# Expert-FFN row layout with tail zeroing moved to sync-queue DMAs, and a reordered hand-over from the expert FFN into the second attention

A Trainium2 kernel in raw Bass, reviewed for correctness before it was run.

## The reference

~~~python
import numpy as np
import jax
import jax.numpy as jnp
def _softmax(x, axis=-1):
    return jax.nn.softmax(x, axis=axis)
def _gelu(x):
    return jax.nn.gelu(x, approximate=True)
def _silu(x):
    return jax.nn.silu(x)
def _sigmoid(x):
    return jax.nn.sigmoid(x)
def _layernorm(x, axis=-1, eps=1e-05):
    m = jnp.mean(x, axis=axis, keepdims=True)
    v = jnp.var(x, axis=axis, keepdims=True)
    return (x - m) / jnp.sqrt(v + eps)
def _scatter_add(tgt, idx, src, axis=0):
    return tgt.at[idx].add(src)
def _segment_sum(src, seg, n):
    return jax.ops.segment_sum(src, seg, n)
kernel_name = 'mk_xattn_ffn_d2_seqx_r8_992da3'
def setup_inputs(seed: int=0):
    np.random.seed(seed)
    _w = jnp.asarray
    def _rec_inputs():
        import jax
        import jax.numpy as jnp
        _rk = jax.random.key(seed)
        x = 7.22e-05 + 1 * jax.random.normal(jax.random.fold_in(_rk, 1), (128, 64, 128), jnp.float32)
        _lenS = 64 - jax.random.randint(jax.random.fold_in(_rk, 7), (128,), 0, max(1, 64 // 4) + 1, jnp.int32)
        _lenS2 = 64 - jax.random.randint(jax.random.fold_in(_rk, 8), (128,), 0, max(1, 64 // 4) + 1, jnp.int32)
        _ctx_1024P = jax.random.normal(jax.random.fold_in(_rk, 11), (128, 16, 128), jnp.float32)
        _ctx_1024c = jax.random.dirichlet(jax.random.fold_in(_rk, 511), 0.3 * jnp.ones((16,), jnp.float32), (128, 64))
        _ctx_1024t = jnp.einsum('bsk,bkd->bsd', _ctx_1024c, _ctx_1024P)
        _ctx_1024t = _ctx_1024t * jax.lax.rsqrt(jnp.mean(jnp.square(_ctx_1024t)) + 1e-12) * 0.953939
        ctx_1024 = 4.13588e-05 + 0.999923 * (_ctx_1024t + 0.3 * jax.random.normal(jax.random.fold_in(_rk, 611), (128, 64, 128), jnp.float32))
        itok_BxS2_0_2047 = jax.random.randint(jax.random.fold_in(_rk, 12), (128, 64), 0, 256, jnp.int32)
        _validS = jnp.arange(64)[None, :] < _lenS[:, None]
        _validS2 = jnp.arange(64)[None, :] < _lenS2[:, None]
        _causal = jnp.tril(jnp.ones((64, 64), dtype=bool))
        mask_SxS2_bk1 = jnp.broadcast_to(_validS2[0:1, :], (64, 64))
        mask_BxS2_bf0 = jnp.logical_not(jnp.ones((128, 64), dtype=bool))
        return (x, ctx_1024, itok_BxS2_0_2047, mask_SxS2_bk1, mask_BxS2_bf0)
    x, ctx_1024, itok_BxS2_0_2047, mask_SxS2_bk1, mask_BxS2_bf0 = _rec_inputs()
    def _L0_xattn_setup():
        import jax, jax.numpy as jnp
        import numpy as np
        DIM = 128
        HEADS = 16
        HEAD_DIM = DIM // HEADS
        SCALE = HEAD_DIM ** (-0.5)
        key = jax.random.key(seed)
        ks = jax.random.split(key, 13)
        B, Nq, Nk = (4, 256, 256)
        s = DIM ** (-0.5)
        return {'query': jax.random.normal(ks[0], (B, Nq, DIM), jnp.float32), 'key': jax.random.normal(ks[1], (B, Nk, DIM), jnp.float32), 'value': jax.random.normal(ks[2], (B, Nk, DIM), jnp.float32), 'qpos': jax.random.randint(ks[3], (B, Nq), 0, Nq), 'kpos': jax.random.randint(ks[4], (B, Nk), 0, Nk), 'Wq': jax.random.normal(ks[5], (DIM, DIM), jnp.float32) * s, 'bq': jnp.zeros((DIM,), jnp.float32), 'Wk': jax.random.normal(ks[6], (DIM, DIM), jnp.float32) * s, 'bk': jnp.zeros((DIM,), jnp.float32), 'Wv': jax.random.normal(ks[7], (DIM, DIM), jnp.float32) * s, 'bv': jnp.zeros((DIM,), jnp.float32), 'Wo': jax.random.normal(ks[8], (DIM, DIM), jnp.float32) * s, 'bo': jnp.zeros((DIM,), jnp.float32)}
    _L0_xattn_all = _L0_xattn_setup()
    _L0_xattn_in = {k: v for k, v in _L0_xattn_all.items() if k in ('Wq', 'bq', 'Wk', 'bk', 'Wv', 'bv', 'Wo', 'bo')}
    del _L0_xattn_all
    def _L0_ffn_setup():
        import jax, jax.numpy as jnp
        import numpy as np
        TOP_K = 2
        key = jax.random.key(seed)
        k1, k2, k3, k4 = jax.random.split(key, 4)
        B, T, C, E = (4, 256, 128, 8)
        x = jax.random.normal(k1, (B, T, C), dtype=jnp.float32)
        Wg = jax.random.normal(k2, (C, E), dtype=jnp.float32) * 0.02
        W1 = jax.random.normal(k3, (E, C, 4 * C), dtype=jnp.float32) * 0.02
        W2 = jax.random.normal(k4, (E, 4 * C, C), dtype=jnp.float32) * 0.02
        return {'x': x, 'Wg': Wg, 'W1': W1, 'W2': W2}
    _L0_ffn_all = _L0_ffn_setup()
    _L0_ffn_in = {k: v for k, v in _L0_ffn_all.items() if k in ('Wg', 'W1', 'W2')}
    del _L0_ffn_all
    def _L1_xattn_setup():
        import jax, jax.numpy as jnp
        import numpy as np
        B, T, D, H = (2, 256, 128, 16)
        DK = D // H
        SCALE = 1.0 / float(np.sqrt(DK))
        key0 = jax.random.key(seed)
        ks = jax.random.split(key0, 12)
        std = 0.02
        inp = {'query': jax.random.normal(ks[0], (B, T, D), jnp.float32), 'key': jax.random.normal(ks[1], (B, T, D), jnp.float32), 'value': jax.random.normal(ks[2], (B, T, D), jnp.float32), 'Wq': jax.random.normal(ks[3], (D, D), jnp.float32) * std, 'bq': jnp.zeros((D,), jnp.float32), 'Wk': jax.random.normal(ks[4], (D, D), jnp.float32) * std, 'bk': jnp.zeros((D,), jnp.float32), 'Wv': jax.random.normal(ks[5], (D, D), jnp.float32) * std, 'bv': jnp.zeros((D,), jnp.float32), 'Wo': jax.random.normal(ks[6], (D, D), jnp.float32) * std, 'bo': jnp.zeros((D,), jnp.float32), 'attn_mask': jnp.triu(jnp.ones((T, T), jnp.bool_), k=1), 'key_padding_mask': jnp.zeros((B, T), jnp.bool_)}
        return inp
    _L1_xattn_all = _L1_xattn_setup()
    _L1_xattn_in = {k: v for k, v in _L1_xattn_all.items() if k in ('Wq', 'bq', 'Wk', 'bk', 'Wv', 'bv', 'Wo', 'bo')}
    del _L1_xattn_all
    def _L1_ffn_setup():
        import jax, jax.numpy as jnp
        import numpy as np
        import math
        BETA = 0.9
        THRESHOLD = 1.0
        NUM_STEPS = 5
        ALPHA = 2.0
        @jax.custom_vjp
        def spike_fn(u):
            return (u > 0).astype(u.dtype)
        def _spike_fwd(u):
            return (spike_fn(u), u)
        def _spike_bwd(u, g):
            s = jnp.pi / 2.0 * ALPHA * u
            return (g * (ALPHA / 2.0) / (1.0 + s * s),)
        spike_fn.defvjp(_spike_fwd, _spike_bwd)
        key = jax.random.key(seed)
        k1, k2, k3 = jax.random.split(key, 3)
        n_embd = 128
        x = jax.random.normal(k1, (4, 256, n_embd), dtype=jnp.float32)
        W_fc = jax.random.normal(k2, (4 * n_embd, n_embd), dtype=jnp.float32) / math.sqrt(n_embd)
        W_proj = jax.random.normal(k3, (n_embd, 4 * n_embd), dtype=jnp.float32) / math.sqrt(4 * n_embd)
        return {'x': x, 'W_fc': W_fc, 'W_proj': W_proj}
    _L1_ffn_all = _L1_ffn_setup()
    _L1_ffn_in = {k: v for k, v in _L1_ffn_all.items() if k in ('W_fc', 'W_proj')}
    del _L1_ffn_all
    return {'x': x, 'ctx_1024': ctx_1024, 'itok_BxS2_0_2047': itok_BxS2_0_2047, 'mask_SxS2_bk1': mask_SxS2_bk1, 'mask_BxS2_bf0': mask_BxS2_bf0, 'L0_xattn_Wq': _L0_xattn_in['Wq'], 'L0_xattn_bq': _L0_xattn_in['bq'], 'L0_xattn_Wk': _L0_xattn_in['Wk'], 'L0_xattn_bk': _L0_xattn_in['bk'], 'L0_xattn_Wv': _L0_xattn_in['Wv'], 'L0_xattn_bv': _L0_xattn_in['bv'], 'L0_xattn_Wo': _L0_xattn_in['Wo'], 'L0_xattn_bo': _L0_xattn_in['bo'], 'L0_ffn_Wg': _L0_ffn_in['Wg'], 'L0_ffn_W1': _L0_ffn_in['W1'], 'L0_ffn_W2': _L0_ffn_in['W2'], 'L1_xattn_Wq': _L1_xattn_in['Wq'], 'L1_xattn_bq': _L1_xattn_in['bq'], 'L1_xattn_Wk': _L1_xattn_in['Wk'], 'L1_xattn_bk': _L1_xattn_in['bk'], 'L1_xattn_Wv': _L1_xattn_in['Wv'], 'L1_xattn_bv': _L1_xattn_in['bv'], 'L1_xattn_Wo': _L1_xattn_in['Wo'], 'L1_xattn_bo': _L1_xattn_in['bo'], 'L1_ffn_W_fc': _L1_ffn_in['W_fc'], 'L1_ffn_W_proj': _L1_ffn_in['W_proj']}
def reference(x, ctx_1024, itok_BxS2_0_2047, mask_SxS2_bk1, mask_BxS2_bf0, L0_xattn_Wq, L0_xattn_bq, L0_xattn_Wk, L0_xattn_bk, L0_xattn_Wv, L0_xattn_bv, L0_xattn_Wo, L0_xattn_bo, L0_ffn_Wg, L0_ffn_W1, L0_ffn_W2, L1_xattn_Wq, L1_xattn_bq, L1_xattn_Wk, L1_xattn_bk, L1_xattn_Wv, L1_xattn_bv, L1_xattn_Wo, L1_xattn_bo, L1_ffn_W_fc, L1_ffn_W_proj):
    import jax
    import jax.numpy as jnp
    def _L0_xattn_ref(query, key, value, qpos, kpos, Wq, bq, Wk, bk, Wv, bv, Wo, bo):
        import jax, jax.numpy as jnp
        import numpy as np
        DIM = 128
        HEADS = 16
        HEAD_DIM = DIM // HEADS
        SCALE = HEAD_DIM ** (-0.5)
        B, Nq, C = query.shape
        def split_heads(x):
            return x.reshape(x.shape[0], x.shape[1], HEADS, HEAD_DIM).transpose(0, 2, 1, 3)
        q = split_heads(query @ Wq + bq)
        k = split_heads(key @ Wk + bk)
        v = split_heads(value @ Wv + bv)
        attn = jnp.einsum('bhqd,bhkd->bhqk', q, k) * SCALE
        attn = jax.nn.softmax(attn, axis=-1)
        x = jnp.einsum('bhqk,bhkd->bhqd', attn, v)
        x = x.transpose(0, 2, 1, 3).reshape(B, Nq, C)
        return x @ Wo + bo
    def _L0_ffn_ref(x, Wg, W1, W2):
        import jax, jax.numpy as jnp
        import numpy as np
        TOP_K = 2
        B, T, C = x.shape
        E = W1.shape[0]
        xf = x.reshape(-1, C)
        N = xf.shape[0]
        gate = jax.nn.softmax(xf @ Wg, axis=-1)
        top_w, top_i = jax.lax.top_k(gate, TOP_K)
        top_w = top_w / (top_w.sum(axis=-1, keepdims=True) + 1e-09)
        h = jnp.maximum(jnp.einsum('nc,ecf->nef', xf, W1), 0.0)
        y = jnp.einsum('nef,efc->nec', h, W2)
        comb = jnp.zeros((N, E), dtype=xf.dtype).at[jnp.arange(N)[:, None], top_i].add(top_w)
        out = jnp.einsum('nec,ne->nc', y, comb)
        return out.reshape(B, T, C)
    def _L1_xattn_ref(query, key, value, Wq, bq, Wk, bk, Wv, bv, Wo, bo, attn_mask, key_padding_mask):
        import jax, jax.numpy as jnp
        import numpy as np
        B, T, D, H = (2, 256, 128, 16)
        DK = D // H
        SCALE = 1.0 / float(np.sqrt(DK))
        Bq, Tq, _ = query.shape
        Tk = key.shape[1]
        q = (query @ Wq.T + bq).reshape(Bq, Tq, H, DK)
        k = (key @ Wk.T + bk).reshape(Bq, Tk, H, DK)
        v = (value @ Wv.T + bv).reshape(Bq, Tk, H, DK)
        scores = jnp.einsum('bqhd,bkhd->bhqk', q, k) * jnp.float32(SCALE)
        neg_inf = jnp.float32(-jnp.inf)
        scores = jnp.where(attn_mask[None, None, :, :], neg_inf, scores)
        scores = jnp.where(key_padding_mask[:, None, None, :], neg_inf, scores)
        attn = jax.nn.softmax(scores, axis=-1)
        out = jnp.einsum('bhqk,bkhd->bqhd', attn, v).reshape(Bq, Tq, D)
        return out @ Wo.T + bo
    def _L1_ffn_ref(x, W_fc, W_proj):
        import jax, jax.numpy as jnp
        import numpy as np
        import math
        BETA = 0.9
        THRESHOLD = 1.0
        NUM_STEPS = 5
        ALPHA = 2.0
        @jax.custom_vjp
        def spike_fn(u):
            return (u > 0).astype(u.dtype)
        def _spike_fwd(u):
            return (spike_fn(u), u)
        def _spike_bwd(u, g):
            s = jnp.pi / 2.0 * ALPHA * u
            return (g * (ALPHA / 2.0) / (1.0 + s * s),)
        spike_fn.defvjp(_spike_fwd, _spike_bwd)
        h = jnp.square(jax.nn.relu(jnp.einsum('bsd,fd->bsf', x, W_fc)))
        y = jnp.einsum('bsf,df->bsd', h, W_proj)
        def step(mem, _):
            reset = jax.lax.stop_gradient(spike_fn(mem - THRESHOLD))
            mem_new = BETA * mem + y - reset * THRESHOLD
            spk = spike_fn(mem_new - THRESHOLD)
            return (mem_new, spk)
        mem0 = jnp.zeros_like(y)
        _, spks = jax.lax.scan(step, mem0, None, length=NUM_STEPS)
        return jnp.sum(spks, axis=0) / NUM_STEPS
    x = x + _L0_xattn_ref(_layernorm(x, axis=-1), ctx_1024, ctx_1024, itok_BxS2_0_2047, itok_BxS2_0_2047, L0_xattn_Wq, L0_xattn_bq, L0_xattn_Wk, L0_xattn_bk, L0_xattn_Wv, L0_xattn_bv, L0_xattn_Wo, L0_xattn_bo)
    x = x + _L0_ffn_ref(_layernorm(x, axis=-1), L0_ffn_Wg, L0_ffn_W1, L0_ffn_W2)
    x = x + _L1_xattn_ref(_layernorm(x, axis=-1), ctx_1024, ctx_1024, L1_xattn_Wq, L1_xattn_bq, L1_xattn_Wk, L1_xattn_bk, L1_xattn_Wv, L1_xattn_bv, L1_xattn_Wo, L1_xattn_bo, mask_SxS2_bk1, mask_BxS2_bf0)
    x = x + _L1_ffn_ref(_layernorm(x, axis=-1), L1_ffn_W_fc, L1_ffn_W_proj)
    return x
_drawn_inputs = setup_inputs
def setup_inputs(seed=0):
    import zlib
    import numpy as np
    out = dict(_drawn_inputs(seed))
    spreads = {'L0_xattn_bq': (0.0, 0.1),
     'L0_xattn_bk': (0.0, 2.0),
     'L0_xattn_bv': (0.0, 0.1),
     'L0_xattn_bo': (0.0, 0.1),
     'L1_xattn_bq': (0.0, 2.0),
     'L1_xattn_bk': (0.0, 2.0),
     'L1_xattn_bv': (0.0, 0.282),
     'L1_xattn_bo': (0.0, 0.1)}
    factors = {'L1_xattn_Wq': 8.0, 'L1_xattn_Wk': 8.0}
    for name, (base, spread) in spreads.items():
        noise = np.random.default_rng([zlib.crc32(name.encode()), seed]).standard_normal(out[name].shape)
        drawn = base * np.exp(spread * noise) if base else spread * noise
        out[name] = jnp.asarray(drawn.astype(out[name].dtype))
    for name, factor in factors.items():
        out[name] = (out[name] * factor).astype(out[name].dtype)
    return out
~~~

## The kernel before

This version passed the check below.

Parts that the change does not touch are left out, as marked.

~~~python
from contextlib import ExitStack
import concourse.bass as bass
from concourse import mybir
ALU = mybir.AluOpType
ACT = mybir.ActivationFunctionType
AX = mybir.AxisListType
F32 = mybir.dt.float32
BF16 = mybir.dt.bfloat16
U8 = mybir.dt.uint8
U32 = mybir.dt.uint32
P = 128
BATCH, SEQ, DIM = 128, 64, 128
HEADS, HEAD = 16, 8
TOKENS = BATCH * SEQ
TILES = 4
CHUNK = TILES * P
CHUNKS = TOKENS // CHUNK
HALVES = 2 * TILES
HH = HEADS // 2
PAIRS = HEADS // 2
VW = 2 * (HEAD + 1)
EXPERTS, FF = 8, 512
FC = FF // P
SCALE = HEAD ** -0.5
EPS = 1e-5
MASKED = -3.0e38
TOP = 2
ROWS = 256
HALF_ROWS = ROWS // P
BLOCKS = (TOP * TOKENS + EXPERTS * (ROWS - 1)) // ROWS
REGION = TOKENS
SPARE = EXPERTS * REGION
UNUSED = SPARE + ROWS
SCRATCH = UNUSED + EXPERTS * ROWS
RING = 4
LOOPS = (CHUNKS - 4) // RING
STEPS, BETA, THRESHOLD = 5, 0.9, 1.0
def program(nc, d):
    ctx = ExitStack()
    with ctx:
        def sb(name, shape, dt=F32):
            return ctx.enter_context(nc.sbuf_tensor(name, shape, dt))
        def sem(name):
            return ctx.enter_context(nc.semaphore(name))
        bank = [ctx.enter_context(nc.psum_tensor(f"bank{i}", [P, 512], F32)) for i in range(8)]
        x = sb("x", [P, CHUNKS * TILES, DIM])
        ident = sb("ident", [P, P])
        identb = sb("identb", [P, P], BF16)
        head_mask = sb("head_mask", [P, HH])
        lower = sb("lower", [P, EXPERTS, EXPERTS])
        before = sb("before", [P, P])
        beforeb = sb("beforeb", [P, P], BF16)
        onesb = sb("onesb", [P, P], BF16)
        region = sb("region", [P, EXPERTS])
        starts = sb("starts", [P, REGION // ROWS])
        block_no = sb("block_no", [P, 1])
        tail_rows = sb("tail_rows", [P, HALF_ROWS, EXPERTS])
        unused = sb("unused", [P, HALF_ROWS, EXPERTS])
        w_attn = [sb(f"w_attn{l}", [P, 4, DIM]) for l in range(2)]
        b_qk = [sb(f"b_qk{l}", [P, 2, 2]) for l in range(2)]
        b_v = [sb(f"b_v{l}", [P, 1]) for l in range(2)]
        b_o = [sb(f"b_o{l}", [P, DIM]) for l in range(2)]
        w_gate = sb("w_gate", [P, EXPERTS])
        w12 = sb("w12", [P, 2, EXPERTS, FF])
        w_fc = sb("w_fc", [P, FF])
        w_proj = sb("w_proj", [P, FC, DIM])
        pad_words = sb("pad_words", [P, CHUNKS * TILES, SEQ // 4], U32)
        attn_words = sb("attn_words", [P, SEQ // 4], U32)
        mask_add = sb("mask_add", [P, CHUNKS * TILES, SEQ], BF16)
        stats = [sb(f"stats{i}", [P, TILES, 6]) for i in range(2)]
        meanvar = [sb(f"meanvar{i}", [P, TILES, 2]) for i in range(2)]
        var = sb("var", [P, TILES])
# ... lines 73 to 114 left out
        row_of = sb("row_of", [P, CHUNKS, TOP * TILES])
        result_row = sb("result_row", [P, CHUNKS, TOP * TILES], U32)
        moved = sb("moved", [P, EXPERTS])
        moved_by = sb("moved_by", [P, CHUNKS, TOP * TILES])
        weight_of = sb("weight_of", [P, CHUNKS, TOP * TILES])
        counts = sb("counts", [P, EXPERTS])
        nblocks = sb("nblocks", [P, EXPERTS])
        started = sb("started", [P, EXPERTS, REGION // ROWS])
        first_block = sb("first_block", [P, EXPERTS])
        earlier = sb("earlier", [P, EXPERTS, EXPERTS])
        within = sb("within", [P, EXPERTS])
        active = sb("active", [P, EXPERTS])
        active_in = sb("active_in", [P, EXPERTS])
        candidate = sb("candidate", [P, EXPERTS])
        block_info = sb("block_info", [P, 3])
        block_row = sb("block_row", [1, P], U32)
        block_expert = sb("block_expert", [1, P], U32)
        tail = sb("tail", [P, HALF_ROWS, EXPERTS])
        tail_in = sb("tail_in", [P, HALF_ROWS, EXPERTS])
        tail_to = sb("tail_to", [P, HALF_ROWS, EXPERTS], U32)
        zeros = sb("zeros", [P, DIM])
        x_in = [sb(f"x_in{i}", [P, HALF_ROWS, DIM]) for i in range(2)]
        x_inT = [sb(f"x_inT{i}", [P, ROWS]) for i in range(2)]
        hid = [sb(f"hid{i}", [P, FC, CHUNK]) for i in range(2)]
        w_now = [hid[i][:, 0:2, :] for i in range(2)]
        hidden_e = [hid[i][:, 2:4, :].rearrange("p a (b t) -> p (a b) t", t=ROWS) for i in range(2)]
        y_out = [sb(f"y_out{i}", [P, HALF_ROWS, DIM]) for i in range(2)]
        rows_now = [sb(f"rows_now{i}", [P, TOP * TILES], U32) for i in range(2)]
        y_in = [sb(f"y_in{i}", [P, TOP * TILES, DIM]) for i in range(2)]
        n = (STEPS + 1) * CHUNK
        neg = [room[0][:, t * CHUNK:(t + 1) * CHUNK] for t in range(STEPS)]
# ... lines 146 to 151 left out
        by_expert = nc.dram_tensor("by_expert", (SCRATCH, DIM), F32).ap()
        results = nc.dram_tensor("results", (BLOCKS * ROWS, DIM), F32).ap()
# ... lines 154 to 162 left out
        A = [dict() for _ in range(2)]
        for l in range(2):
            for name in ("ctx_in0", "ctx_in1", "ctx_turned", "x_turned", "k_made", "q_made", "v_made", "scores",
                         "turned", "pv", "o_turned", "wo", "ctx_evac", "x_evac", "k_evac", "k_ready", "q_ready",
                         "exp", "o_evac", "stats", "rstd", "xhat", "x_bias", "sub", "o_norm", "v_ready", "residual", "bias"):
                A[l][name] = sem(f"s{l}_{name}")
        R = {n: sem(f"sr_{n}") for n in ("stats", "rstd", "xhat", "x_turned", "x_evac", "gate", "dist", "gexp",
                                         "logits", "selected", "place", "placed", "rows", "rows_taken", "scattered", "seen", "counts",
                                         "tails", "zeroed", "spare", "info", "turned_info", "table", "result_rows")}
        E = {n: sem(f"se_{n}") for n in ("in0", "in1", "turned", "evac", "w1", "w2", "hidden", "relu", "y", "out",
                                         "stored0", "stored1", "gathered0", "gathered1", "added")}
        F = {n: sem(f"sf_{n}") for n in ("stats", "rstd", "xhat", "spikes", "count",  "x_turned", "x_evac", "hidden", "relu", "square", "y", "y_evac",
                                         "out")}
        block = ctx.enter_context(nc.Block())
        def tiles_of(t, c):
            return [t[:, bass.ds(c * TILES + j, 1), :].rearrange("p a d -> p (a d)") for j in range(TILES)]
        def chunk_of(t, c):
            return t[:, bass.ds(c * TILES, TILES), :]
        N_FIRST = 16 * (2 + 4 + 4 + 1 + 1)
        N_CONST = 16 * (4 + 4 + 1 + 1 + 4 + 12)
        @block.sync
        def _(sp):
            def const(dst, src, **how):
                sp.dma_start(dst, src, **how).then_inc(landed[0], 16)
            landed = [s_first]
            const(ident[:, :], d["ident"])
            const(head_mask[:, :], d["head_mask"])
            sp.dma_start(ctx_in[0][:, :, :], ctx_d[:, 0:TILES, :]).then_inc(A[0]["ctx_in0"], 16)
            sp.dma_start(x[:, 0:TILES, :], x_d[:, 0:TILES, :]).then_inc(s_x[0], 16)
            for l in range(2):
# ... lines 193 to 195 left out
                for i, n in enumerate(("Wq", "Wk", "Wv", "Wo")):
                    const(w_attn[l][:, i, :], d[f"{n}{l}"])
                for i, n in enumerate(("bq", "bk")):
                    for b in range(2):
                        const(b_qk[l][64 * b:64 * b + 64, i, :], d[f"{n}{l}"].rearrange("(g p) -> p g", g=2),
                              allow_slow_non_contiguous=True)
                const(b_v[l][:, :], d[f"bv{l}"].rearrange("(p a) -> p a", a=1))
                const(b_o[l][:, :], d[f"bo{l}"].rearrange("(a d) -> a d", a=1).broadcast_to([P, DIM]))
            sp.dma_start(ctx_in[1][:, :, :], ctx_d[:, TILES:2 * TILES, :]).then_inc(A[0]["ctx_in1"], 16)
            for b in range(2):
                const(attn_words[64 * b:64 * b + 64, :], d["attn_mask"])
                m = d["pad_mask"].rearrange("(a n b) k -> a b n k", a=1, b=2)[:, b, :, :]
                const(pad_words[64 * b:64 * b + 64, :, :], m.broadcast_to([64, CHUNKS * TILES, SEQ // 4]))
            const(lower[:, :, :], d["lower"])
            const(before[:, :], d["before"])
            const(region[:, :], d["region"])
            const(starts[:, :], d["starts"])
            const(block_no[:, :], d["block_no"])
            const(tail_rows[:, :, :], d["tail_rows"])
            const(unused[:, :, :], d["unused"])
            const(w_gate[:, :], d["Wg"])
            const(w12[:, 0, :, :], d["W1"].rearrange("e c f -> c e f"))
            const(w12[:, 1, :, :].rearrange("p e (s c) -> p (e s) c", s=FC),
                  d["W2"].rearrange("e (s f) c -> f (e s) c", f=P))
            const(w_fc[:, :], d["W_fcT"])
            const(w_proj[:, :, :], d["W_projT"].rearrange("(s f) c -> f s c", f=P))
            with sp.Fori(0, CHUNKS // 2 - 1) as i:
                for p in range(2):
                    c = 2 * i + p
                    sp.wait_ge(s_x[p], 16 * (i + 1))
                    sp.dma_start(chunk_of(x, c + 2), chunk_of(x_d, c + 2)).then_inc(s_x[p], 16)
                    sp.wait_ge(A[0]["ctx_turned"], c + 1)
                    sp.dma_start(ctx_in[p][:, :, :], chunk_of(ctx_d, c + 2)).then_inc(A[0][f"ctx_in{p}"], 16)
            sp.wait_ge(s_setup, 1)
            sp.dma_start(by_expert[SPARE:SPARE + ROWS, :].rearrange("(n p) d -> p n d", p=P),
                  zeros[:, :].rearrange("p (a d) -> p a d", a=1).broadcast_to([P, HALF_ROWS, DIM]))\
              .then_inc(R["spare"], 16)
            sp.wait_ge(R["scattered"], 16 * TOP * TILES * CHUNKS)
            sp.wait_ge(R["zeroed"], 16 * HALF_ROWS * EXPERTS)
            sp.wait_ge(R["spare"], 16)
            sp.wait_ge(R["table"], 1)
            rows = [sp.alloc_register(f"load_row{i}") for i in range(2)]
            def load_block(p, r, turned):
                if turned is not None:
                    sp.wait_ge(E["turned"], turned)
                at = sp.snap(r, min_val=0, max_val=UNUSED - ROWS)
                sp.dma_start(x_in[p][:, :, :], by_expert[bass.ds(at, ROWS), :].rearrange("(n p) d -> p n d", p=P))\
                  .then_inc(E[f"in{p}"], 16)
            sp.load(rows, block_row[0:1, 0:2])
            for p in range(2):
                load_block(p, rows[p], None)
            with sp.Fori(0, BLOCKS // 2 - 1) as i:
                sp.load(rows, block_row[0:1, bass.ds(2 * i + 2, 2)])
                for p in range(2):
                    load_block(p, rows[p], 2 * i + p + 1)
            sp.load(rows, block_row[0:1, BLOCKS - 1:BLOCKS + 1])
            load_block(0, rows[0], BLOCKS - 2)
            sp.wait_ge(A[0]["ctx_turned"], CHUNKS)
# ... lines 254 to 266 left out
        def _(dve):
# ... lines 268 to 278 left out
            dve.tensor_copy(identb[:, :], ident[:, :]).then_inc(s_setup, 1)
            def make_masks():
                dve.wait_ge(s_const, N_CONST)
                am = attn_words[:, :].bitcast(U8).rearrange("p (a k) -> p a k", a=1)
                for c in range(0, CHUNKS * TILES, CHUNKS):
# ... lines 284 to 287 left out
                dve.tensor_scalar(mask_add[:, :, :], mask_add[:, :, :], MASKED, None, ALU.mult)\
                   .then_inc(s_setup, 1)
            def add_expert(c, slot, p, i):
                if slot == 0:
                    dve.wait_ge(E[f"gathered{p}"], 16 * TOP * TILES * (i + 1))
# ... lines 293 to 297 left out
                if slot == TOP - 1:
                    last.then_inc(E["added"], 1)
            def take_stats(c, n=0):
                for j, t in enumerate(tiles_of(x, c)):
                    dve.bn_stats(stats[n][:, j, :], t)
            def mean_var(done, n=0):
                for j in range(TILES):
                    last = dve.bn_aggr(meanvar[n][:, j, :], stats[n][:, j, :])
# ... lines 306 to 310 left out
            def choose(c):
# ... lines 312 to 322 left out
                t = top[:, :].rearrange("p (j a) -> p j a", a=1).broadcast_to([P, TILES, EXPERTS])
                dve.tensor_tensor(gexp[:, :, :], logits[:, :, :], t, ALU.subtract).then_inc(R["dist"], 1)
                dve.tensor_tensor(equal[:, :, :, :], equal[:, :, :, :], low, ALU.mult)
                yield
# ... lines 327 to 364 left out
            def attention(l):
# ... lines 366 to 374 left out
                def shift(u):
                    m = row_max[u % 2][:, :].rearrange("p (h a) -> p h a", a=1).broadcast_to([P, HH, SEQ])
                    dve.tensor_tensor(shifted[u % 2][:, :, :], bank[u % 2][:, :].rearrange("p (h k) -> p h k", h=HH),
                                      m, ALU.subtract).then_inc(s["sub"], 1)
                def mask_k(c, p, heads):
                    dve.wait_ge(s["k_evac"], c + 1)
# ... lines 381 to 399 left out
                def residual(c, p):
                    dve.wait_ge(s["wo"], c + 1)
                    dve.wait_ge(s["x_bias"], c + 1)
                    dve.tensor_tensor(chunk_of(x, c), bank[7][:, :].rearrange("p (j d) -> p j d", j=TILES),
                                      x_bias[p][:, :, :], ALU.add).then_inc(s["residual"], 1)
                def chunk(c, i, p, first, last, ahead, back):
                    top_score(c, 0)
                    if l == 0 and back >= 3:
# ... lines 408 to 410 left out
                    for u in range(HALVES):
# ... lines 412 to 441 left out
                        if l == 1 and u in (5, 6) and ahead is not None:
                            add_expert(c + 2, u - 5, p, ahead)
                        if u in (3, 4, 5) and not last:
                            mask_k(c + 1, 1 - p, (range(4, 6), range(6, 7), range(7, 8))[u - 3])
                    invert_sums(c, 2)
                    dve.drain()
                    normalise()
                    if l == 0 and back >= 2:
                        next(choosing)
                        dve.drain()
                        next(choosing)
                dve.wait_ge(s["bias"], 1)
                dve.tensor_tensor(b_o[l][:, :], b_o[l][:, :], bank[7][:, 0:DIM], ALU.add).then_inc(s["bias"], 1)
                if l == 0:
                    dve.wait_ge(s_x[0], 16)
                take_stats(0)
                dve.drain()
                mean_var(s["stats"])
                mask_k(0, 0, range(HH // 2, HH))
                if l == 0:
                    for c in range(3):
                        if c == 2:
                            dve.wait_ge(s_const, N_CONST)
                            dve.tensor_copy(beforeb[:, :], before[:, :]).then_inc(s_setup, 1)
                        chunk(c, (c + 1) // 2 + 1, c % 2, c == 0, False, None, c)
                    with dve.Fori(0, LOOPS) as i:
                        for q in range(RING):
                            chunk(RING * i + 3 + q, 2 * i + 3 + q // 2, (3 + q) % 2, False, False, None, 3)
                    chunk(CHUNKS - 1, 0, 1, False, True, None, 3)
                else:
                    chunk(0, 1, 0, True, False, 1, 0)
                    with dve.Fori(0, CHUNKS // 2 - 2) as i:
                        for p in range(2):
                            chunk(2 * i + 1 + p, i + 2, 1 - p, False, False, i + 1 + p, 0)
                    chunk(CHUNKS - 3, CHUNKS // 2, 1, False, False, CHUNKS // 2 - 1, 0)
                    chunk(CHUNKS - 2, CHUNKS // 2, 0, False, False, None, 0)
                    chunk(CHUNKS - 1, 0, 1, False, True, None, 0)
# ... lines 479 to 484 left out
            dve.drain()
            take_stats(CHUNKS - 1, 1)
            dve.drain()
            mean_var(R["stats"], 1)
            for c in range(CHUNKS - 3, CHUNKS):
                for step in find_rows(c):
                    dve.drain()
                if c < CHUNKS - 1:
                    for step in choose(c + 1):
                        dve.drain()
            def each(t, n):
                return t[:, :].rearrange("p (e a) -> p e a", a=1).broadcast_to([P, EXPERTS, n])
            def halves(t):
                return t[:, :].rearrange("p (a e) -> p a e", a=1).broadcast_to([P, HALF_ROWS, EXPERTS])
            dve.wait_ge(R["counts"], 1)
            dve.tensor_copy(counts[:, :], bank[5][:, 0:EXPERTS])
            dve.drain()
            n = REGION // ROWS
            dve.tensor_tensor(started[:, :, :], starts[:, :].rearrange("p (a n) -> p a n", a=1)
                              .broadcast_to([P, EXPERTS, n]), each(counts, n), ALU.is_lt)
            dve.tensor_tensor(tail[:, :, :], tail_rows[:, :, :], halves(counts), ALU.add)
            dve.drain()
            dve.tensor_reduce(nblocks[:, :], started[:, :, :], AX.X, ALU.add)
            dve.drain()
            dve.tensor_scalar(active[:, :], nblocks[:, :], float(ROWS), None, ALU.mult)
            dve.drain()
            dve.tensor_tensor(tail_in[:, :, :], tail[:, :, :], halves(active), ALU.is_lt)
            dve.tensor_tensor(tail[:, :, :], tail[:, :, :], halves(region), ALU.add)
            dve.drain()
            dve.tensor_tensor(tail[:, :, :], tail[:, :, :], unused[:, :, :], ALU.subtract)
            dve.drain()
            dve.tensor_tensor(tail[:, :, :], tail[:, :, :], tail_in[:, :, :], ALU.mult)
            dve.drain()
            dve.tensor_tensor(tail_to[:, :, :], tail[:, :, :], unused[:, :, :], ALU.add).then_inc(R["tails"], 1)
            n_others = nblocks[:, :].rearrange("p (a e) -> p a e", a=1).broadcast_to([P, EXPERTS, EXPERTS])
            dve.tensor_tensor(earlier[:, :, :], lower[:, :, :], n_others, ALU.mult)
            dve.drain()
            dve.tensor_reduce(first_block[:, :], earlier[:, :, :], AX.X, ALU.add)
            dve.drain()
            dve.tensor_scalar(within[:, :], first_block[:, :], -1.0, block_no[:, 0:1], ALU.mult, ALU.add)
            dve.drain()
            dve.tensor_tensor(active_in[:, :], within[:, :], nblocks[:, :], ALU.is_lt)
            dve.scalar_tensor_tensor(out=candidate[:, :], in0=within[:, :], scalar=float(ROWS), in1=region[:, :],
                                     op0=ALU.mult, op1=ALU.add)
            dve.drain()
            dve.scalar_tensor_tensor(out=active[:, :], in0=within[:, :], scalar=0.0, in1=active_in[:, :],
                                     op0=ALU.is_ge, op1=ALU.mult)
            dve.drain()
            dve.tensor_tensor(candidate[:, :], candidate[:, :], active[:, :], ALU.mult)
            dve.tensor_tensor(active_in[:, :], region[:, :], active[:, :], ALU.mult)
            dve.tensor_reduce(block_info[:, 2:3], active[:, :], AX.X, ALU.add)
            dve.drain()
            dve.tensor_reduce(block_info[:, 0:1], candidate[:, :], AX.X, ALU.add)
            dve.tensor_reduce(block_info[:, 1:2], active_in[:, :], AX.X, ALU.add)
            dve.drain()
            dve.tensor_scalar(block_info[:, 2:3], block_info[:, 2:3], 0.5, float(SPARE), ALU.is_lt, ALU.mult)
            dve.tensor_scalar(block_info[:, 1:2], block_info[:, 1:2], 1.0 / REGION, None, ALU.mult)
            dve.drain()
            dve.tensor_tensor(block_info[:, 0:1], block_info[:, 0:1], block_info[:, 2:3], ALU.add)\
               .then_inc(R["info"], 1)
            dve.wait_ge(R["turned_info"], 1)
            dve.tensor_copy(block_row[:, :], bank[5][0:1, 0:P]).then_inc(R["table"], 1)
            dve.tensor_copy(block_expert[:, :], bank[5][0:1, P:2 * P]).then_inc(R["table"], 1)
            dve.drain()
            dve.tensor_scalar(moved[:, :], nblocks[:, :], -float(ROWS), float(REGION), ALU.mult, ALU.add)
            dve.drain()
            for e in reversed(range(1, EXPERTS)):
                dve.tensor_scalar(moved_by[:, :, :], row_of[:, :, :], float(e * REGION), moved[:, e - 1:e],
                                  ALU.is_ge, ALU.mult)
                dve.drain()
                dve.tensor_tensor(row_of[:, :, :], row_of[:, :, :], moved_by[:, :, :], ALU.subtract)
                dve.drain()
            dve.tensor_copy(result_row[:, :, :], row_of[:, :, :]).then_inc(R["result_rows"], 1)
            experts_now = [dve.alloc_register(f"expert{i}") for i in range(3)]
            def lay_weights(b, p, r, k, free):
                if free is not None:
                    dve.wait_ge(free, 2 * (b - 1) if k == 0 else b - 1)
                e = dve.snap(r, min_val=0, max_val=EXPERTS - 1)
                dve.tensor_copy(w_now[p][:, k, :], w12[:, k:k + 1, bass.ds(e, 1), :].rearrange("p k a f -> p (k a f)"))\
                   .then_inc(E[f"w{k + 1}"], 1)
            def take_tokens(b, p, first):
                dve.wait_ge(E["turned"], b + 1)
                if not first:
                    dve.wait_ge(E["hidden"], 2 * (b - 1))
                dve.tensor_copy(x_inT[p][:, :], bank[4 + p][:, 0:ROWS]).then_inc(E["evac"], 1)
            dve.load(experts_now, block_expert[0:1, 0:3])
            lay_weights(0, 0, experts_now[0], 0, None)
            for p in range(2):
# ... lines 573 to 575 left out
            with dve.Fori(1, BLOCKS // 2) as i:
                dve.load(experts_now, block_expert[0:1, bass.ds(2 * i, 3)])
                for p in range(2):
                    take_tokens(2 * i + p, p, False)
                    lay_weights(2 * i + p + 1, 1 - p, experts_now[p + 1], 0, E["hidden"])
                    lay_weights(2 * i + p, p, experts_now[p], 1, E["y"])
            dve.load(experts_now, block_expert[0:1, BLOCKS - 1:BLOCKS + 2])
            take_tokens(BLOCKS - 1, 0, False)
            lay_weights(BLOCKS - 1, 0, experts_now[0], 1, E["y"])
            make_masks()
            dve.wait_ge(E["out"], BLOCKS)
            for c in range(2):
                add_expert(c, 0, c, 0)
                dve.drain()
                add_expert(c, 1, c, 0)
                dve.drain()
            attention(1)
            def spiking(c, p, last):
                dve.wait_ge(F["y_evac"], c + 1)
                for t in range(STEPS - 1):
                    dve.scalar_tensor_tensor(out=mem[:, :], in0=neg[t][:, :], scalar=-BETA, in1=y_sb[p][:, :],
                                             op0=ALU.mult, op1=ALU.add)
                    if t == 0 and not last:
                        take_stats(c + 3)
                    dve.drain()
                    dve.scalar_tensor_tensor(out=neg[t + 1][:, :], in0=neg[t][:, :], scalar=-THRESHOLD,
                                             in1=mem[:, :], op0=ALU.is_lt, op1=ALU.subtract)
                    if t == STEPS - 2 and not last:
                        dve.wait_ge(F["xhat"], c + 3)
                    dve.tensor_scalar(spikes[p][:, t, :], neg[t][:, :], -THRESHOLD, None, ALU.is_lt)
                    if t == STEPS - 2 and not last:
                        mean_var(F["stats"])
                    if t < STEPS - 2:
                        dve.drain()
# ... lines 610 to 645 left out
        def _(pool):
# ... lines 647 to 649 left out
            def layer_norm(c, s, n=0):
                pool.wait_ge(s["stats"], c + 1)
                pool.tensor_tensor(var[:, :], meanvar[n][:, :, 1], eps[:, :], ALU.add)
                pool.drain()
# ... lines 654 to 664 left out
                pool.drain()
                pool.tensor_scalar(shift[n][:, :], square[:, :], -1.0, None, ALU.mult).then_inc(s["rstd"], 1)
            def scatter(c, q):
                pool.wait_ge(R["rows"], c + 1)
# ... lines 669 to 672 left out
                for k in range(TOP):
                    for j in range(TILES):
                        pool.indirect_dma_start(by_expert[:, :], bass.IndirectOffsetOnAxis(
                            ap=rows_to[:, k, j:j + 1], axis=0), routed[q][:, j, :], None).then_inc(R["scattered"], 16)
                pool.wait_ge(R["scattered"], 16 * TOP * TILES * (c + 1))
            def attention(l):
                s = A[l]
                def chunk(c, p, first, ahead, q=None):
                    layer_norm(c, s)
                    if not first:
                        pool.wait_ge(s["residual"], c - 1)
                    bo = b_o[l][:, :].rearrange("p (a d) -> p a d", a=1).broadcast_to([P, TILES, DIM])
                    pool.tensor_tensor(x_bias[p][:, :, :], chunk_of(x, c), bo, ALU.add).then_inc(s["x_bias"], 1)
                    if l == 0 and q is None and c >= 2 or q is not None:
                        if q is not None or c > 2:
                            pool.wait_ge(R["xhat"], c - 2)
                        layer_norm(c - 2, R, 1)
                    if q is not None:
                        scatter(c - RING, q)
                    if l == 1 and ahead:
                        gather(c + 2, p, False)
                if l == 1:
                    gather(0, 0, True)
                    gather(1, 1, True)
                pool.wait_ge(s["bias"], 2)
                for p in range(2):
                    chunk(p, p, True, True)
                if l == 0:
                    for c in range(2, RING):
                        chunk(c, c % 2, False, False)
                    with pool.Fori(1, CHUNKS // RING) as i:
                        for q in range(RING):
                            chunk(RING * i + q, q % 2, False, False, q)
                    return
                with pool.Fori(1, CHUNKS // 2 - 1) as i:
                    for p in range(2):
                        chunk(2 * i + p, p, False, True)
                for p in range(2):
                    chunk(CHUNKS - 2 + p, p, False, False)
            attention(0)
            pool.wait_ge(R["xhat"], CHUNKS - 2)
            layer_norm(CHUNKS - 2, R, 1)
            scatter(CHUNKS - 4, (CHUNKS - 4) % RING)
            pool.wait_ge(R["xhat"], CHUNKS - 1)
            layer_norm(CHUNKS - 1, R, 1)
            for c in range(CHUNKS - 3, CHUNKS):
                scatter(c, c % RING)
            pool.wait_ge(R["tails"], 1)
            for k in range(HALF_ROWS):
                for e in range(EXPERTS):
                    pool.indirect_dma_start(by_expert[:, :], bass.IndirectOffsetOnAxis(
                        ap=tail_to[:, k, e:e + 1], axis=0), zeros[:, :], None).then_inc(R["zeroed"], 16)
            def gather(c, p, first):
                if not first:
                    pool.wait_ge(E["added"], c - 1)
                rows = result_row[:, bass.ds(c, 1), :].rearrange("p a k -> p (a k)")
                pool.tensor_tensor(rows_now[p][:, :], rows, zeros[:, 0:TOP * TILES].bitcast(U32), ALU.add)
                pool.drain()
                for k in range(TOP * TILES):
                    pool.indirect_dma_start(y_in[p][:, k, :], None, results[:, :], bass.IndirectOffsetOnAxis(
                        ap=rows_now[p][:, k:k + 1], axis=0)).then_inc(E[f"gathered{p}"], 16)
            pool.wait_ge(R["result_rows"], 1)
            pool.wait_ge(E["stored0"], 16 * (BLOCKS // 2 + 1))
# ... lines 736 to 740 left out
        def _(act):
# ... lines 742 to 761 left out
            def attention(l):
# ... lines 763 to 806 left out
                def take_o(c, j, b):
                    act.wait_ge(s["o_turned"], TILES * c + j + 1)
                    copy(oT[:, :], bank[b][:, 0:P]).then_inc(s["o_evac"], 1)
                def chunk(c, p, first, last, back=0, q=None):
                    exponent(c, 0)
                    if not first:
# ... lines 813 to 948 left out
        def _(pe):
# ... lines 950 to 966 left out
            def count_before(c):
# ... lines 968 to 974 left out
                pe.matmul(out, onesb[:, :], seen[:, :].rearrange("p (a e) -> p a e", a=1)
                          .broadcast_to([P, TILES, EXPERTS]), start=False, stop=True).then_inc(R["place"], 1)
            def attention(l):
                s = A[l]
# ... lines 979 to 1041 left out
                def project_o(c, j, first=False):
# ... lines 1043 to 1046 left out
                    if j == TILES - 1:
                        ins.then_inc(s["wo"], 1)
                def chunk(c, i, p, first, last, back=0, q=None):
                    if back >= 3:
                        pe.wait_ge(s["q_ready"], c + 1)
# ... lines 1052 to 1107 left out
                pe.matmul(bank[7][:, 0:DIM], b_v[l][:, :].broadcast_to([P, P]), wo, start=True, stop=True)\
                  .then_inc(s["bias"], 1)
                turn_ctx(0, 0, 0)
                make_k(0)
# ... lines 1112 to 1116 left out
                if l == 0:
                    for c in range(3):
                        if c == 2:
                            pe.wait_ge(s_const, N_CONST)
                            pe.wait_ge(s_setup, 2)
                        chunk(c, (c + 1) // 2, c % 2, c == 0, False, c, c % RING)
# ... lines 1123 to 1141 left out
            pe.wait_ge(R["placed"], CHUNKS)
            pe.matmul(bank[5][:, 0:EXPERTS], onesb[:, :], seen[:, :], start=True, stop=True).then_inc(R["counts"], 1)
            pe.wait_ge(R["info"], 1)
            for k in range(2):
# ... lines 1146 to 1246 left out
def kernel(x, ctx_1024, itok_BxS2_0_2047, mask_SxS2_bk1, mask_BxS2_bf0,
# ... lines 1248 to 1256 left out
    arrays = {
        "x": lay(x).reshape(TOKENS, DIM), "ctx": lay(ctx_1024).reshape(TOKENS, DIM),
        "attn_mask": lay(mask_SxS2_bk1).view(np.uint32), "pad_mask": lay(mask_BxS2_bf0).view(np.uint32),
        "Wq0": lay(L0_xattn_Wq), "Wk0": lay(L0_xattn_Wk), "Wv0": lay(L0_xattn_Wv), "Wo0": lay(L0_xattn_Wo),
        "Wq1": lay(np.asarray(L1_xattn_Wq).T), "Wk1": lay(np.asarray(L1_xattn_Wk).T),
        "Wv1": lay(np.asarray(L1_xattn_Wv).T), "Wo1": lay(np.asarray(L1_xattn_Wo).T),
        "bq0": lay(L0_xattn_bq), "bk0": lay(L0_xattn_bk), "bv0": lay(L0_xattn_bv), "bo0": lay(L0_xattn_bo),
        "bq1": lay(L1_xattn_bq), "bk1": lay(L1_xattn_bk), "bv1": lay(L1_xattn_bv), "bo1": lay(L1_xattn_bo),
        "Wg": lay(L0_ffn_Wg), "W1": lay(L0_ffn_W1), "W2": lay(L0_ffn_W2),
        "W_fcT": lay(np.asarray(L1_ffn_W_fc).T), "W_projT": lay(np.asarray(L1_ffn_W_proj).T),
        "ident": np.eye(P, dtype=np.float32),
        "head_mask": (np.arange(P)[:, None] % 64 // HEAD == np.arange(HH)[None, :]).astype(np.float32),
        "before": np.triu(np.ones((P, P), np.float32), 1),
        "region": np.tile(np.arange(EXPERTS, dtype=np.float32) * REGION, (P, 1)),
        "starts": np.tile(np.arange(0, REGION, ROWS, dtype=np.float32), (P, 1)),
        "block_no": np.arange(P, dtype=np.float32)[:, None].copy(),
        "tail_rows": np.tile(np.arange(ROWS, dtype=np.float32).reshape(HALF_ROWS, P).T[:, :, None], (1, 1, EXPERTS)),
        "unused": (UNUSED + np.arange(EXPERTS * ROWS, dtype=np.float32).reshape(EXPERTS, HALF_ROWS, P)
                   .transpose(2, 1, 0)).astype(np.float32),
        "lower": np.broadcast_to(np.tril(np.ones((EXPERTS, EXPERTS), np.float32), -1), (P, EXPERTS, EXPERTS)).copy(),
    }
    nc = bacc.Bacc("TRN2", target_bir_lowering=False, num_devices=1)
    d = {n: nc.dram_tensor(f"in_{n}", a.shape, mybir.dt.from_np(a.dtype), kind="ExternalInput").ap()
         for n, a in arrays.items()}
    d["out"] = nc.dram_tensor("out", (TOKENS, DIM), F32, kind="ExternalOutput").ap()
    program(nc, d)
    r = run_bass_kernel_spmd(nc, [{f"in_{n}": a for n, a in arrays.items()}], core_ids=[0])
    return r.results[0]["out"].reshape(BATCH, SEQ, DIM)
~~~

## The change

Each expert's region of `by_expert` grows by one block, so the rows after its last token can be zeroed with one contiguous 256-row DMA at a register-held address. This replaces the 16 indirect scatters on the Pool queue and the long Vector computation of their targets. The block table takes expert numbers from a small constant instead of dividing by the region size. The attention mask is built before the expert FFN, and the first two expert additions move into the second attention so that chunk 0's layer norm can start before chunk 1's gather.

~~~diff
--- before.py
+++ after.py
@@ -27,12 +27,11 @@
 TOP = 2
 ROWS = 256
 HALF_ROWS = ROWS // P
 BLOCKS = (TOP * TOKENS + EXPERTS * (ROWS - 1)) // ROWS
-REGION = TOKENS
+REGION = TOKENS + ROWS
 SPARE = EXPERTS * REGION
-UNUSED = SPARE + ROWS
-SCRATCH = UNUSED + EXPERTS * ROWS
+SCRATCH = SPARE + ROWS
 RING = 4
 LOOPS = (CHUNKS - 4) // RING
 STEPS, BETA, THRESHOLD = 5, 0.9, 1.0
 def program(nc, d):
@@ -53,10 +52,9 @@
         onesb = sb("onesb", [P, P], BF16)
         region = sb("region", [P, EXPERTS])
         starts = sb("starts", [P, REGION // ROWS])
         block_no = sb("block_no", [P, 1])
-        tail_rows = sb("tail_rows", [P, HALF_ROWS, EXPERTS])
-        unused = sb("unused", [P, HALF_ROWS, EXPERTS])
+        expert_no = sb("expert_no", [P, EXPERTS])
         w_attn = [sb(f"w_attn{l}", [P, 4, DIM]) for l in range(2)]
         b_qk = [sb(f"b_qk{l}", [P, 2, 2]) for l in range(2)]
         b_v = [sb(f"b_v{l}", [P, 1]) for l in range(2)]
         b_o = [sb(f"b_o{l}", [P, DIM]) for l in range(2)]
@@ -128,11 +126,9 @@
         candidate = sb("candidate", [P, EXPERTS])
         block_info = sb("block_info", [P, 3])
         block_row = sb("block_row", [1, P], U32)
         block_expert = sb("block_expert", [1, P], U32)
-        tail = sb("tail", [P, HALF_ROWS, EXPERTS])
-        tail_in = sb("tail_in", [P, HALF_ROWS, EXPERTS])
-        tail_to = sb("tail_to", [P, HALF_ROWS, EXPERTS], U32)
+        first_free = sb("first_free", [1, EXPERTS], U32)
         zeros = sb("zeros", [P, DIM])
         x_in = [sb(f"x_in{i}", [P, HALF_ROWS, DIM]) for i in range(2)]
         x_inT = [sb(f"x_inT{i}", [P, ROWS]) for i in range(2)]
         hid = [sb(f"hid{i}", [P, FC, CHUNK]) for i in range(2)]
@@ -178,9 +174,9 @@
             return [t[:, bass.ds(c * TILES + j, 1), :].rearrange("p a d -> p (a d)") for j in range(TILES)]
         def chunk_of(t, c):
             return t[:, bass.ds(c * TILES, TILES), :]
         N_FIRST = 16 * (2 + 4 + 4 + 1 + 1)
-        N_CONST = 16 * (4 + 4 + 1 + 1 + 4 + 12)
+        N_CONST = 16 * (4 + 4 + 1 + 1 + 4 + 11)
         @block.sync
         def _(sp):
             def const(dst, src, **how):
                 sp.dma_start(dst, src, **how).then_inc(landed[0], 16)
@@ -210,10 +206,9 @@
             const(before[:, :], d["before"])
             const(region[:, :], d["region"])
             const(starts[:, :], d["starts"])
             const(block_no[:, :], d["block_no"])
-            const(tail_rows[:, :, :], d["tail_rows"])
-            const(unused[:, :, :], d["unused"])
+            const(expert_no[:, :], d["expert_no"])
             const(w_gate[:, :], d["Wg"])
             const(w12[:, 0, :, :], d["W1"].rearrange("e c f -> c e f"))
             const(w12[:, 1, :, :].rearrange("p e (s c) -> p (e s) c", s=FC),
                   d["W2"].rearrange("e (s f) c -> f (e s) c", f=P))
@@ -226,20 +221,27 @@
                     sp.dma_start(chunk_of(x, c + 2), chunk_of(x_d, c + 2)).then_inc(s_x[p], 16)
                     sp.wait_ge(A[0]["ctx_turned"], c + 1)
                     sp.dma_start(ctx_in[p][:, :, :], chunk_of(ctx_d, c + 2)).then_inc(A[0][f"ctx_in{p}"], 16)
             sp.wait_ge(s_setup, 1)
-            sp.dma_start(by_expert[SPARE:SPARE + ROWS, :].rearrange("(n p) d -> p n d", p=P),
-                  zeros[:, :].rearrange("p (a d) -> p a d", a=1).broadcast_to([P, HALF_ROWS, DIM]))\
+            no_tokens = zeros[:, :].rearrange("p (a d) -> p a d", a=1).broadcast_to([P, HALF_ROWS, DIM])
+            sp.dma_start(by_expert[SPARE:SPARE + ROWS, :].rearrange("(n p) d -> p n d", p=P), no_tokens)\
               .then_inc(R["spare"], 16)
+            free = [sp.alloc_register(f"free{e}") for e in range(EXPERTS)]
+            sp.wait_ge(R["tails"], 1)
+            sp.load(free, first_free[0:1, 0:EXPERTS])
+            for e in range(EXPERTS):
+                at = sp.snap(free[e], min_val=e * REGION, max_val=e * REGION + TOKENS)
+                sp.dma_start(by_expert[bass.ds(at, ROWS), :].rearrange("(n p) d -> p n d", p=P), no_tokens)\
+                  .then_inc(R["zeroed"], 16)
             sp.wait_ge(R["scattered"], 16 * TOP * TILES * CHUNKS)
-            sp.wait_ge(R["zeroed"], 16 * HALF_ROWS * EXPERTS)
+            sp.wait_ge(R["zeroed"], 16 * EXPERTS)
             sp.wait_ge(R["spare"], 16)
             sp.wait_ge(R["table"], 1)
             rows = [sp.alloc_register(f"load_row{i}") for i in range(2)]
             def load_block(p, r, turned):
                 if turned is not None:
                     sp.wait_ge(E["turned"], turned)
-                at = sp.snap(r, min_val=0, max_val=UNUSED - ROWS)
+                at = sp.snap(r, min_val=0, max_val=SPARE)
                 sp.dma_start(x_in[p][:, :, :], by_expert[bass.ds(at, ROWS), :].rearrange("(n p) d -> p n d", p=P))\
                   .then_inc(E[f"in{p}"], 16)
             sp.load(rows, block_row[0:1, 0:2])
             for p in range(2):
@@ -453,11 +455,18 @@
                 dve.wait_ge(s["bias"], 1)
                 dve.tensor_tensor(b_o[l][:, :], b_o[l][:, :], bank[7][:, 0:DIM], ALU.add).then_inc(s["bias"], 1)
                 if l == 0:
                     dve.wait_ge(s_x[0], 16)
-                take_stats(0)
-                dve.drain()
-                mean_var(s["stats"])
+                for c in range(2):
+                    if l == 1:
+                        add_expert(c, 0, c, 0)
+                        dve.drain()
+                        add_expert(c, 1, c, 0)
+                        dve.drain()
+                    if c == 0:
+                        take_stats(0)
+                        dve.drain()
+                        mean_var(s["stats"])
                 mask_k(0, 0, range(HH // 2, HH))
                 if l == 0:
                     for c in range(3):
                         if c == 2:
@@ -493,30 +502,18 @@
                     for step in choose(c + 1):
                         dve.drain()
             def each(t, n):
                 return t[:, :].rearrange("p (e a) -> p e a", a=1).broadcast_to([P, EXPERTS, n])
-            def halves(t):
-                return t[:, :].rearrange("p (a e) -> p a e", a=1).broadcast_to([P, HALF_ROWS, EXPERTS])
             dve.wait_ge(R["counts"], 1)
             dve.tensor_copy(counts[:, :], bank[5][:, 0:EXPERTS])
             dve.drain()
             n = REGION // ROWS
             dve.tensor_tensor(started[:, :, :], starts[:, :].rearrange("p (a n) -> p a n", a=1)
                               .broadcast_to([P, EXPERTS, n]), each(counts, n), ALU.is_lt)
-            dve.tensor_tensor(tail[:, :, :], tail_rows[:, :, :], halves(counts), ALU.add)
+            dve.tensor_tensor(first_free[:, :], counts[0:1, :], region[0:1, :], ALU.add).then_inc(R["tails"], 1)
             dve.drain()
             dve.tensor_reduce(nblocks[:, :], started[:, :, :], AX.X, ALU.add)
             dve.drain()
-            dve.tensor_scalar(active[:, :], nblocks[:, :], float(ROWS), None, ALU.mult)
-            dve.drain()
-            dve.tensor_tensor(tail_in[:, :, :], tail[:, :, :], halves(active), ALU.is_lt)
-            dve.tensor_tensor(tail[:, :, :], tail[:, :, :], halves(region), ALU.add)
-            dve.drain()
-            dve.tensor_tensor(tail[:, :, :], tail[:, :, :], unused[:, :, :], ALU.subtract)
-            dve.drain()
-            dve.tensor_tensor(tail[:, :, :], tail[:, :, :], tail_in[:, :, :], ALU.mult)
-            dve.drain()
-            dve.tensor_tensor(tail_to[:, :, :], tail[:, :, :], unused[:, :, :], ALU.add).then_inc(R["tails"], 1)
             n_others = nblocks[:, :].rearrange("p (a e) -> p a e", a=1).broadcast_to([P, EXPERTS, EXPERTS])
             dve.tensor_tensor(earlier[:, :, :], lower[:, :, :], n_others, ALU.mult)
             dve.drain()
             dve.tensor_reduce(first_block[:, :], earlier[:, :, :], AX.X, ALU.add)
@@ -530,16 +527,15 @@
             dve.scalar_tensor_tensor(out=active[:, :], in0=within[:, :], scalar=0.0, in1=active_in[:, :],
                                      op0=ALU.is_ge, op1=ALU.mult)
             dve.drain()
             dve.tensor_tensor(candidate[:, :], candidate[:, :], active[:, :], ALU.mult)
-            dve.tensor_tensor(active_in[:, :], region[:, :], active[:, :], ALU.mult)
+            dve.tensor_tensor(active_in[:, :], expert_no[:, :], active[:, :], ALU.mult)
             dve.tensor_reduce(block_info[:, 2:3], active[:, :], AX.X, ALU.add)
             dve.drain()
             dve.tensor_reduce(block_info[:, 0:1], candidate[:, :], AX.X, ALU.add)
             dve.tensor_reduce(block_info[:, 1:2], active_in[:, :], AX.X, ALU.add)
             dve.drain()
             dve.tensor_scalar(block_info[:, 2:3], block_info[:, 2:3], 0.5, float(SPARE), ALU.is_lt, ALU.mult)
-            dve.tensor_scalar(block_info[:, 1:2], block_info[:, 1:2], 1.0 / REGION, None, ALU.mult)
             dve.drain()
             dve.tensor_tensor(block_info[:, 0:1], block_info[:, 0:1], block_info[:, 2:3], ALU.add)\
                .then_inc(R["info"], 1)
             dve.wait_ge(R["turned_info"], 1)
@@ -554,8 +550,9 @@
                 dve.drain()
                 dve.tensor_tensor(row_of[:, :, :], row_of[:, :, :], moved_by[:, :, :], ALU.subtract)
                 dve.drain()
             dve.tensor_copy(result_row[:, :, :], row_of[:, :, :]).then_inc(R["result_rows"], 1)
+            make_masks()
             experts_now = [dve.alloc_register(f"expert{i}") for i in range(3)]
             def lay_weights(b, p, r, k, free):
                 if free is not None:
                     dve.wait_ge(free, 2 * (b - 1) if k == 0 else b - 1)
@@ -581,15 +578,9 @@
                     lay_weights(2 * i + p, p, experts_now[p], 1, E["y"])
             dve.load(experts_now, block_expert[0:1, BLOCKS - 1:BLOCKS + 2])
             take_tokens(BLOCKS - 1, 0, False)
             lay_weights(BLOCKS - 1, 0, experts_now[0], 1, E["y"])
-            make_masks()
             dve.wait_ge(E["out"], BLOCKS)
-            for c in range(2):
-                add_expert(c, 0, c, 0)
-                dve.drain()
-                add_expert(c, 1, c, 0)
-                dve.drain()
             attention(1)
             def spiking(c, p, last):
                 dve.wait_ge(F["y_evac"], c + 1)
                 for t in range(STEPS - 1):
@@ -692,12 +683,14 @@
                     if l == 1 and ahead:
                         gather(c + 2, p, False)
                 if l == 1:
                     gather(0, 0, True)
+                pool.wait_ge(s["bias"], 2)
+                chunk(0, 0, True, False)
+                if l == 1:
                     gather(1, 1, True)
-                pool.wait_ge(s["bias"], 2)
-                for p in range(2):
-                    chunk(p, p, True, True)
+                    gather(2, 0, False)
+                chunk(1, 1, True, True)
                 if l == 0:
                     for c in range(2, RING):
                         chunk(c, c % 2, False, False)
                     with pool.Fori(1, CHUNKS // RING) as i:
@@ -716,13 +709,8 @@
             pool.wait_ge(R["xhat"], CHUNKS - 1)
             layer_norm(CHUNKS - 1, R, 1)
             for c in range(CHUNKS - 3, CHUNKS):
                 scatter(c, c % RING)
-            pool.wait_ge(R["tails"], 1)
-            for k in range(HALF_ROWS):
-                for e in range(EXPERTS):
-                    pool.indirect_dma_start(by_expert[:, :], bass.IndirectOffsetOnAxis(
-                        ap=tail_to[:, k, e:e + 1], axis=0), zeros[:, :], None).then_inc(R["zeroed"], 16)
             def gather(c, p, first):
                 if not first:
                     pool.wait_ge(E["added"], c - 1)
                 rows = result_row[:, bass.ds(c, 1), :].rearrange("p a k -> p (a k)")
@@ -1269,11 +1257,9 @@
         "before": np.triu(np.ones((P, P), np.float32), 1),
         "region": np.tile(np.arange(EXPERTS, dtype=np.float32) * REGION, (P, 1)),
         "starts": np.tile(np.arange(0, REGION, ROWS, dtype=np.float32), (P, 1)),
         "block_no": np.arange(P, dtype=np.float32)[:, None].copy(),
-        "tail_rows": np.tile(np.arange(ROWS, dtype=np.float32).reshape(HALF_ROWS, P).T[:, :, None], (1, 1, EXPERTS)),
-        "unused": (UNUSED + np.arange(EXPERTS * ROWS, dtype=np.float32).reshape(EXPERTS, HALF_ROWS, P)
-                   .transpose(2, 1, 0)).astype(np.float32),
+        "expert_no": np.tile(np.arange(EXPERTS, dtype=np.float32), (P, 1)),
         "lower": np.broadcast_to(np.tril(np.ones((EXPERTS, EXPERTS), np.float32), -1), (P, EXPERTS, EXPERTS)).copy(),
     }
     nc = bacc.Bacc("TRN2", target_bir_lowering=False, num_devices=1)
     d = {n: nc.dram_tensor(f"in_{n}", a.shape, mybir.dt.from_np(a.dtype), kind="ExternalInput").ap()
~~~

## The check

The check is the build for the chip, then a run in the instruction-level simulator with its race detector on. The run must end, and the outputs must be finite and agree with the reference within bounds. The ways it can end:

A. it passes
B. a data race: two accesses to the same memory (SBUF, PSUM or DRAM) that nothing orders, a PSUM bank conflict among them
C. a semaphore race: a wait that different increments can meet, or an increment or clear that is not ordered with a wait and can change what the wait sees
D. deadlock or hang: instructions wait on each other for ever, whether the build finds the cycle, the simulator stops, or the run times out
E. NaN or inf turns up in an output or on the way
F. wrong values: finite, but they differ from the reference by more than the check allows
G. a read of memory that was never written or still holds another tile's data, or an access out of bounds
H. the build refuses the kernel: no space, an operand or instruction that the hardware rules do not allow, or a check of the builder such as low-precision accumulation
I. the chip stops the program with an error

## The review, before the run

**Row layout.** `REGION` is 8192+256 = 8448, `SPARE` is 67584 and `SCRATCH` is 67840, the same scratch size as before. A token picks two distinct experts, so a count is at most 8192. The zeroed range of expert e ends at most at e·8448+8192+256 = (e+1)·8448. It therefore stays in its own region, and expert 7's ends exactly at `SPARE`. Blocks read up to ceil(count/256)·256 ≤ count+255, so every padding row is zeroed. `starts` has 33 entries, matching `REGION // ROWS`.

**Table.** `candidate` is 256·(33e+b), exact in fp32. Dropping the `1.0 / REGION` multiply and summing `expert_no` avoids an inexact division by 8448. The drain after the two reductions still stands before `R["info"]`. The compaction loop subtracts 8448−256·nblocks per preceding expert, and its thresholds `float(e * REGION)` follow the new size. Each intermediate row stays at or above the next threshold, so it lands at 256·first_block+place.

**Zeroing DMAs.** `first_free` is written once by Vector after `counts` has drained, with an increment of `R["tails"]`. Sync waits for it before `sp.load(free, ...)`. Eight DMAs give 128 increments against `16 * EXPERTS`. Block loads wait on `scattered`, `zeroed`, `spare` and `table`. The zeroing can overlap the last scatters on Pool, but those write places below the count and the zeroing starts at the count. The previous version already had several indirect writes to `by_expert` in flight beside the spare DMA, with nothing ordering them, so disjoint rows are accepted. The snap bounds fit the tensor. Sync's earlier loads are all issued before this new wait, so it starves nobody.

**Constants.** The last group is now `lower`, `before`, `region`, `starts`, `block_no`, `expert_no`, `w_gate`, two for `w12`, `w_fc` and `w_proj`. That is 11, matching `N_CONST`.

**Masks.** `make_masks()` needs only `s_const`, and its `s_setup` increment still comes after the two earlier Vector ones. `mask_add` has its own allocation, and the expert-phase buffers shown are separate. An omitted alias, for instance with `routed` while the last scatters run, cannot be excluded by the visible text, though nothing points to one.

**Hand-over, Vector and Pool.**
- Pool runs `gather(0)`, waits `bias` ≥ 2, then starts chunk 0, which waits `stats` ≥ 1.
- Vector raises `bias` to 2 before it waits for `gathered0` ≥ 128. It adds both slots of chunk 0 with drains, then raises `stats` to 1.
- Pool's chunk 0 then reads a finished x chunk, because its `x_bias` follows the `stats` wait.
- Pool then issues `gather(1)`. Vector waits `gathered1` ≥ 128 with nothing further owed to Pool's chunk 0, so there is no cycle.
- `gather(2)` waits `added` ≥ 1, which is already met before `stats`. That orders the reuse of `y_in[0]` and `rows_now[0]`.
- `gather(3)` follows chunk 1 and waits `added` ≥ 2. The loop then covers gathers 4 to 15, so each chunk is gathered once.
- Pool's chunk 1 waits `stats` ≥ 2. Those statistics come after Vector's addition to chunk 1, so it cannot read x early.
- Vector's chunk 0 needs `gathered0` ≥ 256 from `gather(2)`, which Pool issues before chunk 1.

For `l == 0` the new loop reduces to the old three statements. Pool's `ahead` flag is ignored there.

**Operands.** `first_free` takes fp32 inputs starting at partition 0 and writes uint32, as `tail_to` did. The DMA's broadcast source is the form already used for the spare rows. The dynamic row slice has the form of `load_block`. `E["added"]` still totals one per chunk, and no `gathered` count can run ahead of its waiter.

**Least trusted place.** The eight-register `sp.load` with its eight snaps deserves the least trust, since earlier loads took two or three registers. Next is the concurrent write of `by_expert` from two queues. Neither shows a concrete violation.

Chances: A 82%, B 6%, C 1%, D 3%, E 1%, F 2%, G 1%, H 4%, I 0%.

Forecast: A

## The result

The version passed the check.

## Why

The pass fits the shown lines at each place taken up here.

**Zeroed ranges.** `REGION = TOKENS + ROWS` is 8448. Expert e's range starts at e·8448+count and covers 256 rows. Since count is at most 8192, it ends no later than (e+1)·8448, and for expert 7 that is `SPARE`. The bound `max_val=e * REGION + TOKENS` states the same limit. Had `REGION` stayed at `TOKENS`, an expert before the last with more than 7936 tokens would have had its zeroing run into the next region, where scattered tokens may lie. Counts that large are not run as far as anything shown tells.

**Zeroing beside scattering.** Sync may issue the eight DMAs while Pool still scatters the last chunks. What keeps them apart is the row numbers, since places lie below the count and zeros start at it. Block loads wait for both, on `R["scattered"]` and on `sp.wait_ge(R["zeroed"], 16 * EXPERTS)`, which is 128. Eight DMAs of 16 give exactly 128. The old total, `16 * HALF_ROWS * EXPERTS` or 256, would never have been reached, and Sync would have hung.

**Address hand-over.** `first_free` has one writer, which raises `R["tails"]`. Its input `counts` is drained first, and Sync waits for `R["tails"]` before `sp.load(free, ...)`. All row numbers stay below 2^24, so the fp32 sums are exact.

**Block table.** The old code multiplied by `1.0 / REGION`, exact for 8192 because it is a power of two. For 8448 it is not exact, and a product just under an integer could, if the conversion truncates, have become the wrong expert in the copy to `block_expert`. Summing `expert_no` removes that. `starts` has 33 entries, as `n = REGION // ROWS` needs, and the last entry, 8192, is never below a count. The compaction still works: after a subtraction the row is at least (e−1)·8448, the next threshold.

**Constants.** Two DMAs were removed and one was added. The last term of `N_CONST` fell from 12 to 11. Left at 12, every wait on it would have hung.

**Start of the second attention.** On Pool, `gather(0, 0, True)` stands before `chunk(0, 0, True, False)`, and `gather(1, 1, True)` after it. Pool's chunk 0 waits for `stats` ≥ 1. On Vector, the block under `if c == 0:` raises `stats` between the two additions. Had it stood after the loop, Vector would have waited for `gathered1` ≥ 128 before raising `stats`. Pool would have waited for `stats` before issuing that gather, a deadlock. The drain after `add_expert(c, 1, c, 0)` orders the sums before `take_stats(0)`.

**Gather buffers.** `gather(2, 0, False)` waits for `E["added"]` ≥ 1, so `y_in[0]` is free. It brings `gathered0` to 256, which Vector's chunk 0 awaits. `gather(3)` comes from `chunk(1, 1, True, True)`, and the loop over chunks 2 to 13 issues gathers 4 to 15. Passing `True` to chunk 0 as before would have issued `gather(2)` twice.

**Not settled.** The omitted lines hold the taking of chunk 1's statistics and any alias of `mask_add`. The pass shows that no reported race arose there with these inputs, but not the ordering itself. No run is shown with a single part of the change left out.

## On a chip

The run was in the simulator, so nothing shown tells how the zeroing DMAs and the last indirect scatters behave together on a chip. The Trainium skill's page "DMA: Bandwidth & Descriptors" says that nothing orders DMAs across the 16 engines and that only a full completion count means the data has landed; the code relies on disjoint rows and waits for the full totals.

## The review in hindsight

The forecast was right. Two steps decided it. The first was the range arithmetic, "It therefore stays in its own region, and expert 7's ends exactly at `SPARE`", with 128 increments counted against `16 * EXPERTS`. The second was walking Pool and Vector through the start of the second attention in code order, with the conclusion "so there is no cycle". The review also recounted the constants and saw that dropping the reciprocal avoids an inexact division.

The place it trusted least, the eight-register `sp.load`, held: the build accepted it and the run ended with agreeing values. For the concurrent writes of `by_expert` it argued from the earlier version's spare-row DMA that "disjoint rows are accepted". That was an inference about the race detector, and the pass agrees with it.

One small gap: it gave the order that prevents a cycle, `stats` raised before the wait for `gathered1`, without naming the line that sets it. The `if c == 0:` block inside the loop is what keeps Vector from waiting for the second gather before it releases Pool.

## What to carry to other kernels

When a region size stops being a power of two, look for every reciprocal, threshold and table length derived from it, and check exactness and ends with the largest count. When work moves to another queue, recount the increments of each semaphore against the waits; on a DMA semaphore shared by several transfers in flight together, wait for their full total. When a gather moves behind a consumer's chunk, walk both engines in code order and find the one increment that releases the other before the first one waits.
